# A change to a kernel

A Trainium2 kernel in raw Bass. Each change is traced through the code before it is run; then its result is given, and at the end why.

## The inputs

From the reference program:

~~~python
kernel_name = 'mk_xattn_seq_d4_seqx_r4_3fb1d8'
~~~

The reference program's inputs, by name, type and shape:

~~~text
x: float32 [16, 100, 512]
ctx_2048: float32 [16, 361, 512]
mask_Bx1xSxS2_ff0: float32 [16, 1, 100, 361]
mask_BxS2_bf1: bool [16, 361]
L0_xattn_Wq: float32 [512, 512]
L0_xattn_bq: float32 [512]
L0_xattn_Wk: float32 [512, 128]
L0_xattn_bk: float32 [128]
L0_xattn_Wv: float32 [512, 128]
L0_xattn_bv: float32 [128]
L0_xattn_Wo: float32 [512, 512]
L0_xattn_bo: float32 [512]
L0_xattn_gamma: float32 [512]
L0_xattn_beta: float32 [512]
L1_xattn_ln1_w: float32 [512]
L1_xattn_ln1_b: float32 [512]
L1_xattn_ln2_w: float32 [512]
L1_xattn_ln2_b: float32 [512]
L1_xattn_maa_x: float32 [512]
L1_xattn_maa_w1: float32 [512, 160]
L1_xattn_maa_w2: float32 [5, 32, 512]
L1_xattn_maa_stack: float32 [1, 5, 512]
L1_xattn_time_decay: float32 [512]
L1_xattn_td_w1: float32 [512, 64]
L1_xattn_td_w2: float32 [64, 512]
L1_xattn_u: float32 [32, 16, 1]
L1_xattn_Wr: float32 [512, 512]
L1_xattn_Wk: float32 [512, 512]
L1_xattn_Wv: float32 [512, 512]
L1_xattn_Wg: float32 [512, 512]
L1_xattn_Wo: float32 [512, 512]
L1_xattn_gn_w: float32 [512]
L1_xattn_gn_b: float32 [512]
L1_xattn_ffn_maa_k: float32 [512]
L1_xattn_ffn_maa_r: float32 [512]
L1_xattn_Wfk: float32 [512, 512]
L1_xattn_Wfr: float32 [512, 512]
L1_xattn_Wfv: float32 [512, 512]
L2_xattn_ln1_w: float32 [512]
L2_xattn_ln1_b: float32 [512]
L2_xattn_q_w: float32 [512, 512]
L2_xattn_q_b: float32 [512]
L2_xattn_k_w: float32 [512, 512]
L2_xattn_k_b: float32 [512]
L2_xattn_v_w: float32 [512, 512]
L2_xattn_v_b: float32 [512]
L2_xattn_cproj_w: float32 [512, 512]
L2_xattn_cproj_b: float32 [512]
L2_xattn_ln2_w: float32 [512]
L2_xattn_ln2_b: float32 [512]
L2_xattn_fc_w: float32 [512, 2048]
L2_xattn_fc_b: float32 [2048]
L2_xattn_proj_w: float32 [2048, 512]
L2_xattn_proj_b: float32 [512]
L3_xattn_ln1_w: float32 [512]
L3_xattn_ln1_b: float32 [512]
L3_xattn_ln2_w: float32 [512]
L3_xattn_ln2_b: float32 [512]
L3_xattn_maa_x: float32 [512]
L3_xattn_maa_w1: float32 [512, 160]
L3_xattn_maa_w2: float32 [5, 32, 512]
L3_xattn_maa_stack: float32 [1, 5, 512]
L3_xattn_time_decay: float32 [512]
L3_xattn_td_w1: float32 [512, 64]
L3_xattn_td_w2: float32 [64, 512]
L3_xattn_u: float32 [32, 16, 1]
L3_xattn_Wr: float32 [512, 512]
L3_xattn_Wk: float32 [512, 512]
L3_xattn_Wv: float32 [512, 512]
L3_xattn_Wg: float32 [512, 512]
L3_xattn_Wo: float32 [512, 512]
L3_xattn_gn_w: float32 [512]
L3_xattn_gn_b: float32 [512]
L3_xattn_ffn_maa_k: float32 [512]
L3_xattn_ffn_maa_r: float32 [512]
L3_xattn_Wfk: float32 [512, 512]
L3_xattn_Wfr: float32 [512, 512]
L3_xattn_Wfv: float32 [512, 512]
~~~

## The kernel

This version passes the check below. Parts that the changes do not touch are left out, as marked.

~~~python
from contextlib import ExitStack
import numpy as np
import concourse.bass as bass
from concourse import mybir
F32 = mybir.dt.float32
F32R = mybir.dt.float32r
MASK = mybir.dt.from_np(np.dtype(bool))
ALU = mybir.AluOpType
ACT = mybir.ActivationFunctionType
B, L, S, D = 16, 100, 361, 512
P = 128
C = D // P
T = B * L
NB = 2
N = NB * L
G = B // NB
E = L + 1
HS = 16
HC = P // HS
DM, DD = 32, 64
# ... lines 21 to 27 stand in the diff
        self.sem, self.per = sem, per
    def at(self, i, n=0):
        return i * self.per + n + 1
def ds(i, n):
    return bass.ds(i * n, n)
class Region:
    def __init__(self, arena, start):
        self.arena, self.at = arena, start
    def take(self, *shape):
        n = int(np.prod(shape))
        v = self.arena[:, self.at:self.at + n]
        self.at += (n + 7) // 8 * 8
        assert self.at <= ARENA, self.at
        if len(shape) == 2:
            v = v.rearrange("p (a b) -> p a b", a=shape[0])
        elif len(shape) == 3:
            v = v.rearrange("p (a b c) -> p a b c", a=shape[0], b=shape[1])
        elif len(shape) == 4:
            v = v.rearrange("p (a b c d) -> p a b c d", a=shape[0], b=shape[1], c=shape[2])
        return v
class Core:
    def __init__(self, nc, ctx, dram):
        self.nc, self.ctx, self.dram, self.signals = nc, ctx, dram, []
        self.arena = ctx.enter_context(nc.sbuf_tensor("arena", [P, ARENA], F32))
        r = Region(self.arena, 0)
        self.X = r.take(C, T)
# ... lines 54 to 56 left out
        self.heads_w = r.take(P)
# ... lines 58 to 63 left out
        self.psum = ctx.enter_context(nc.psum_tensor("psum", [P, 8, 512], F32))
        self.bank = [self.psum[:, i, :] for i in range(8)]
        self.wide = [self.psum[:, 2 * i:2 * i + 2, 0:2 * N] for i in range(4)]
# ... lines 67 to 73 left out
    def part(self, w, m, rows=P):
# ... lines 75 to 112 left out
def two(v):
    return v.rearrange("p (a b) n -> p a (b n)", a=2)
def program(nc, dram, out_dram, layers=(0, 1, 2, 3)):
    with ExitStack() as ctx:
        core = Core(nc, ctx, dram)
        shared = RwkvMemory(core)
        stack, after = [], None
# ... lines 120 to 127 left out
        def _(sp):
# ... lines 129 to 139 left out
        def _(pool):
# ... lines 141 to 143 left out
        def _(pe):
# ... lines 145 to 147 left out
        def _(dve):
# ... lines 149 to 151 left out
        def _(act):
            for layer in stack:
                layer.scalar(act)
def norm_signals(core, name, per=2):
    return [core.new_signal(f"{name}_{n}", per) for n in ("mu", "cen", "sq", "var", "lnv", "rstd", "nrm")]
class Norm:
    def __init__(self, core, told, nth, eps, mean_in, var_in):
        self.core, self.nth, self.eps = core, nth + 1, eps
        self.mean_ps, self.var_ps = (core.bank[b][:, 0:N] for b in (mean_in, var_in))
        self.mu, self.cen, self.sq, self.var, self.lnv, self.rstd, self.nrm = told
    def memory(self, r, rs=None):
        self.yc, self.s2 = r.take(C, N), r.take(C, N)
        self.rs = r.take(N) if rs is None else rs
        return self
    def pe_mean(self, pe, src, i):
        for c in range(C):
            mm = pe.matmul(self.mean_ps, self.core.mean_w, src(c), start=c == 0, stop=c == C - 1)
        mm.then_inc(self.mu.sem, 1)
# ... lines 170 to 176 left out
    def pe_var(self, pe, i):
        pe.wait_ge(self.sq.sem, self.sq.at(i, self.nth))
        for c in range(C):
            mm = pe.matmul(self.var_ps, self.core.mean_w, self.s2[:, c, :], start=c == 0,
                           stop=c == C - 1)
        mm.then_inc(self.var.sem, 1)
    def act_rstd(self, act, i):
        act.wait_ge(self.var.sem, self.var.at(i, self.nth))
        act.activation(self.rs, self.var_ps, ACT.Ln,
                       bias=self.core.epsc[:, self.eps:self.eps + 1]).then_inc(self.lnv.sem, 1)
        act.wait_ge(self.lnv.sem, self.lnv.at(i, self.nth))
        act.activation(self.rs, self.rs, ACT.Exp, scale=-0.5).then_inc(self.rstd.sem, 1)
    def scale(self, eng, i):
        eng.wait_ge(self.rstd.sem, self.rstd.at(i, self.nth))
        rs = self.rs.unsqueeze(1).broadcast_to([P, C, N])
        eng.tensor_tensor(self.yc, self.yc, rs, ALU.mult).then_inc(self.nrm.sem, 1)
    def wait_scaled(self, eng, i):
        eng.wait_ge(self.nrm.sem, self.nrm.at(i, self.nth))
def project(pe, core, w, weight, src, k_chunks=C, m_chunks=range(C)):
    for m in m_chunks:
        for k in range(k_chunks):
            mm = pe.matmul(core.part(w, m), weight[:, k, m * P:(m + 1) * P], src(k), start=k == 0,
                           stop=k == k_chunks - 1)
    return mm
# ... lines 201 to 211 stand in the diff
    ffn_v_sum=2, ffn_gated=2, group_done=1)
BACK = DM * 2
class RwkvMemory:
    def __init__(self, core):
        r = Region(core.arena, core.own)
# ... lines 217 to 224 left out
        self.vec = r.take(17, C)
# ... lines 226 to 234 left out
        self.left_early = start + 4 * q + C * 5 * DM
        self.n1 = Norm(core, norm_signals(core, "rw1", 1), 0, 0, 3, 4).memory(r)
        self.xs = r.take(C, NB, E)
        self.sx, self.xx = r.take(C, N), r.take(C, N)
# ... lines 239 to 247 stand in the diff
        self.thr = r.take(C, N)
# ... lines 249 to 258 stand in the diff
    def vec(n, c):
        j = VEC.index(n)
        return m.vec[:, j, c:c + 1]
    def wait(eng, n, i, k=0):
        eng.wait_ge(m.s[n].sem, m.s[n].at(i, k))
    def sem(n):
        return m.s[n].sem
    def xg(g):
        return X[:, :, ds(g, N)]
    def seq(v):
# ... lines 269 to 274 stand in the diff
        return psum[:, b, 0:2 * N]
    def chunk(b, j, a=0, z=P):
        return psum[a:z, b, j * N:(j + 1) * N]
    def item(n):
        cc, q, odd = n // 8, n % 8 // 2, n % 2
        return cc, q, 8 * odd + q, 2 * odd
    def sync(sp):
        n = len(m.front_spans)
# ... lines 283 to 290 stand in the diff
        wait(eng, "weights", occ + 1)
        body(base - 1, -1, front=True, rec=False, back=False, tail=False)
        wait(eng, "weights_back", occ + 1)
        body(base, 0, front=True, rec=True, back=False, tail=False)
        body(base + 1, 1, front=True, rec=True, back=True, tail=False)
        with eng.Fori(2, G - 1) as g:
            body(g + base, g, front=True, rec=True, back=True, tail=True)
        body(base + G - 1, G - 1, front=False, rec=True, back=True, tail=True)
        body(base + G, G, front=False, rec=False, back=True, tail=True)
        body(base + G + 1, G + 1, front=False, rec=False, back=False, tail=True)
# ... lines 301 to 325 stand in the diff
                    cc, q, _, t0 = item(n)
                    rv = m.ring[n % 4].rearrange("p (h c) (b e) -> p h (c b) e", h=2, b=NB)
                    for h in range(2):
                        r0 = 32 * (t0 + h)
                        mm = pe.matmul(psum[r0:r0 + 32, 6 + cc, 0:2 * N], core.red_w[:, 24 - 8 * q:56 - 8 * q],
                                       rv[:, h, :, 0:L], start=q == 0, stop=q == 3)
                mm.then_inc(sem("r_states_sum"), 1)
            def project_half(n, src, h, bank, told):
                for j in range(2):
                    for k in range(C):
                        c = 2 * h + j
                        mm = pe.matmul(chunk(bank, j), m.W[n][:, k, c * P:(c + 1) * P], src[:, k, :], start=k == 0,
                                       stop=k == C - 1)
                mm.then_inc(sem(told), 1)
            def heads(weight, src, told):
                for c in range(C):
                    mm = pe.matmul(chunk(4 + c // 2, c % 2), weight, src[:, c, :], start=True, stop=True)
                mm.then_inc(sem(told), 1)
            def mix(x):
                w, th, r0 = (m.w2, m.tha, DM * x) if x < 4 else (m.low, m.thl, BACK)
                for c in range(C):
# ... lines 347 to 377 stand in the diff
                project_half("fv", m.kk, 1, 3, "ffn_v_sum")
            if back:
                wait(pe, "head_out", b, 1)
                if front:
                    pe.wait_ge(m.n1.lnv.sem, m.n1.lnv.at(f, 1))
# ... lines 383 to 389 stand in the diff
                else:
                    wait(pe, "r", i, 1)
                    wait(pe, "ruk", i, 2)
                project_half("k", m.xm[0], 1, 2, "k_sum")
# ... lines 394 to 400 stand in the diff
                reduce(0, i)
                if tail:
                    wait(pe, "ffn_gated", t, 2)
# ... lines 404 to 416 stand in the diff
                    wait(pe, "r", i, 2)
                    wait(pe, "ruk", i, 4)
                for k in range(C):
                    pe.matmul(chunk(3, 0), m.w1[:, k, 0:P], m.xx[:, k, :], start=k == 0, stop=k == C - 1)
                for k in range(C):
# ... lines 422 to 447 stand in the diff
                wait(pe, "mix_hidden", f, 2)
                if rec:
                    wait(pe, "bonus", i, 1)
# ... lines 451 to 484 stand in the diff
                mix(3)
                wait(pe, "mixed", f, 2)
                wait(pe, "k", f, 1)
# ... lines 488 to 494 stand in the diff
                wait(pe, "decay_hidden", f, 1)
                wait(pe, "mixed", f, 3)
                project_half("v", m.xm[2], 0, 3, "v_sum")
                wait(pe, "mix_term", f, 16)
                for c in range(C):
# ... lines 500 to 506 stand in the diff
                    wait(pe, "gate", i, 2)
# ... lines 508 to 521 stand in the diff
                if front:
                    wait(pe, "r", f, 1)
                    wait(pe, "ruk", f, 2)
# ... lines 525 to 531 stand in the diff
                    wait(pe, "mix_term", f, 20)
                elif rec:
                    wait(pe, "bonus", i, 1)
                project_half("fr", m.xr2, 0, 4, "ffn_r_sum")
        turns(pe, body)
    def vector(dve):
        def body(i, g, front, rec, back, tail):
            f, b, t = i + 1, i - 1, i - 2
            def step(n):
                if not rec:
                    return
# ... lines 543 to 563 stand in the diff
                for c in range(C):
                    dve.scalar_tensor_tensor(m.xm[x][:, c, :], chunk(4 + c // 2, c % 2), vec(f"stack{x}", c),
                                             m.sx[:, c, :], ALU.add, ALU.mult).then_inc(sem("mix_term"), 1)
            def ruk(j, h, bank):
                wait(dve, "r", j, h + 1)
# ... lines 569 to 580 stand in the diff
                                         ALU.mult).then_inc(sem("gate"), 1)
            step(0)
            if front:
                if rec:
                    wait(dve, "mixed", i, 5)
                dve.tensor_copy(m.xs[:, :, :, 0], core.st[:, :, 1, ds(g + 1, NB)]).then_inc(sem("state1_in_xs"), 1)
                m.n1.dve_center(dve, xg(g + 1), f)
            step(1)
            if back:
                if tail:
                    wait(dve, "ffn_k_sum", t, 2)
                wait(dve, "r_states_sum", b, 8)
                wait(dve, "bonus", b, 1)
                dve.tensor_tensor(two(m.og), wide[3], two(m.bon), ALU.add).then_inc(sem("head_out"), 1)
            step(2)
            if tail:
                for h in range(2):
                    wait(dve, "ffn_tanh", t, h + 1)
                    wait(dve, "ffn_v_sum", t, h + 1)
                    dve.scalar_tensor_tensor(half(m.thr, h), half(m.thr, h), 1.0, full(2 + h), ALU.add,
                                             ALU.mult).then_inc(sem("ffn_gated"), 1)
            if back:
                if tail:
                    wait(dve, "ffn_r_sum", t, 2)
# ... lines 605 to 617 stand in the diff
                dve.tensor_tensor(m.oc, m.oc, m.ors, ALU.mult).then_inc(sem("head_normed"), 1)
            step(5)
            if rec:
                ruk(i, 1, 3)
            if front:
                wait(dve, "state1_in_xs", f, 1)
                wait(dve, "xa", f, 4)
                if rec:
                    wait(dve, "mix_term", i, 20)
                dve.tensor_tensor(seq(m.sx), m.xs[:, :, :, 0:L], m.xs[:, :, :, 1:E],
                                  ALU.subtract).then_inc(sem("shift"), 1)
                wait(dve, "shift", f, 1)
                for c in range(C):
# ... lines 631 to 640 stand in the diff
                    wait(dve, "ffn_squared", t, 2)
                dve.scalar_tensor_tensor(m.og2, m.oc, 0.5, m.g, ALU.mult, ALU.mult).then_inc(sem("gated"), 1)
            step(7)
# ... lines 644 to 650 stand in the diff
                dve.tensor_tensor(xg(g - 1), psum[:, 2:4, 0:2 * N].rearrange("p a (b n) -> p a b n", b=2), xg(g - 1),
                                  ALU.add).then_inc(sem("x1"), 1)
            if front:
                if rec:
                    wait(dve, "k_sum", i, 2)
                mix_term(0)
            step(9)
            if back:
                wait(dve, "x1", b, 1)
                m.n2.dve_center(dve, xg(g - 1), b)
                dve.tensor_copy(m.xs2[:, :, :, 0], core.st[:, :, 0, ds(g - 1, NB)]).then_inc(sem("state0_in_xs2"), 1)
# ... lines 662 to 679 left out
            if front:
                if rec:
                    wait(dve, "r_sum", i, 2)
                mix_term(3)
            step(12)
            if back:
                wait(dve, "state0_in_xs2", b, 1)
                wait(dve, "xc", b, 4)
                dve.tensor_tensor(seq(m.sx2), m.xs2[:, :, :, 0:L], m.xs2[:, :, :, 1:E],
                                  ALU.subtract).then_inc(sem("shift2"), 1)
                wait(dve, "shift2", b, 1)
# ... lines 691 to 700 stand in the diff
                    dve.scalar_tensor_tensor(seq(m.xr2)[:, c], seq(m.sx2)[:, c], vec("ffn_maa_r", c),
                                             m.xs2[:, c, :, 1:E], ALU.mult, ALU.add).then_inc(sem("ffn_mix"), 1)
            if front:
                if rec:
                    wait(dve, "bonus_sum", i, 1)
                ruk(f, 0, 2)
            step(14)
            if front:
                if rec:
                    wait(dve, "gate_sum", i, 2)
# ... lines 711 to 721 stand in the diff
            f, b, t = i + 1, i - 1, i - 2
# ... lines 723 to 744 stand in the diff
                    wait(act, "states", b, 16)
                wait(act, "decay_rate", i, 4)
                decay(i, 1)
            if tail:
                wait(act, "ffn_r_sum", t, 2)
                act.activation(half(m.thr, 1), full(5), ACT.Tanh, scale=0.5).then_inc(sem("ffn_tanh"), 1)
            start(1)
            if front:
                if back:
                    wait(act, "gate", b, 2)
                m.n1.act_square(act, f)
            start(2)
            if front:
                if tail:
                    act.wait_ge(m.n2.nrm.sem, m.n2.nrm.at(t, 1))
                m.n1.act_rstd(act, f)
            if back:
                if tail:
                    wait(act, "ffn_v_sum", t, 2)
                wait(act, "head_centred", b, 1)
                act.activation(m.osq, m.oc, ACT.Square).then_inc(sem("head_squares"), 1)
            start(3)
            if rec:
# ... lines 768 to 774 stand in the diff
                    wait(act, "ffn_mix", t, 8)
                act.activation(two(m.ors), wide[2], ACT.Ln, bias=core.epsc[:, 0:1]).then_inc(sem("head_log_var"), 1)
# ... lines 777 to 789 stand in the diff
                    wait(act, "r_states", b, 16)
                act.activation(half(m.r, 1), full(3), ACT.Copy).then_inc(sem("r"), 1)
            start(5)
            if back:
                wait(act, "head_normed", b, 1)
                for c in range(C):
                    act.activation(m.oc[:, c, :], m.oc[:, c, :], ACT.Identity, bias=vec("gn_b", c),
# ... lines 797 to 803 stand in the diff
            start(7)
            if front:
                wait(act, "mix_hidden_sum", f, 1)
                if rec:
                    wait(act, "mix_sum", i, 5)
                act.activation(m.tha, chunk(3, 0), ACT.Tanh).then_inc(sem("mix_hidden"), 1)
                act.activation(m.thl[BACK:BACK + DM, :], chunk(3, 1, BACK, BACK + DM), ACT.Tanh).then_inc(
# ... lines 811 to 816 left out
            if rec:
                wait(act, "gate_sum", i, 1)
                if front:
                    act.wait_ge(m.n1.var.sem, m.n1.var.at(f, 1))
                act.activation(half(m.gt, 0), full(3), ACT.Tanh, scale=0.5).then_inc(sem("gate_tanh"), 1)
            if back:
                if front:
                    act.wait_ge(m.n1.nrm.sem, m.n1.nrm.at(f, 1))
                m.n2.act_rstd(act, b)
            if front:
# ... lines 827 to 833 stand in the diff
                act.activation(half(m.gt, 1), full(2), ACT.Tanh, scale=0.5).then_inc(sem("gate_tanh"), 1)
            if back:
                m.n2.wait_scaled(act, b)
                if tail:
                    wait(act, "ffn_mix", t, 8)
                for c in range(C):
                    act.activation(m.xs2[:, c, :, 1:E], seq(m.n2.yc)[:, c], ACT.Identity, bias=vec("ln2_b", c),
                                   scale=vec("ln2_w", c)).then_inc(sem("xc"), 1)
            if front:
                wait(act, "decay_hidden_sum", f, 1)
                act.activation(m.thl[0:DD, :], chunk(3, 0, 0, DD), ACT.Tanh).then_inc(sem("decay_hidden"), 1)
# ... lines 845 to 851 stand in the diff
                for c in range(C):
                    act.activation(m.e1[:, c, :], chunk(4 + c // 2, c % 2), ACT.Exp, bias=vec("time_decay", c)).then_inc(
# ... lines 854 to 860 stand in the diff
                decay(f, 0)
                wait(act, "r_sum", f, 1)
                if rec:
                    wait(act, "r_states", i, 8)
                act.activation(half(m.r, 0), full(2), ACT.Copy).then_inc(sem("r"), 1)
            start(14)
            start(15)
            if back:
                for h in range(2):
                    wait(act, "ffn_k_sum", b, h + 1)
                    act.activation(half(m.ff, h), full(3 - h), ACT.Relu).then_inc(sem("ffn_relu"), 1)
# ... lines 872 to 875 left out
                act.activation(half(m.thr, 0), full(4), ACT.Tanh, scale=0.5).then_inc(sem("ffn_tanh"), 1)
        turns(act, body)
    def gpsimd(pool):
        def body(i, g, front, rec, back, tail):
            f = i + 1
            def add_token(x):
                wait(pool, "mix_term", f, 4 * x + 4)
                pool.tensor_tensor(seq(m.xm[x]), seq(m.xm[x]), m.xs[:, :, :, 1:E], ALU.add).then_inc(sem("mixed"), 1)
            for n in range(16):
                if rec:
                    if n % 8 == 0:
                        wait(pool, "r", i, n // 8 + 1)
# ... lines 888 to 893 stand in the diff
                if front and n == 14:
                    add_token(4)
        turns(pool, body)
    return Layer(sync, tensor, vector, scalar, gpsimd, (sem("group_done"), m.s["group_done"].at(base + G)),
                 (sem("gate_sum"), m.s["gate_sum"].at(base + G)), m.left_early,
                 (G, lambda g: (sem("group_done"), m.s["group_done"].at(g + base, 1))))
def attention(core, name, after):
    X, part, dram, bank, ident = core.X, core.part, core.dram, core.bank, core.ident
    s = lambda n, per=1: core.new_signal(name + "_" + n, per)
    gqa = name == "L0"
    KC = 1 if gqa else C
# ... lines 905 to 910 left out
    ORDER = (0, 2, 4, 6, 1, 3, 5, 7)
    scale = -1.0 / np.sqrt(D // (32 if gqa else 16))
# ... lines 913 to 920 left out
    def for_all():
        Wo = r.take(C, D)
        vec = r.take(26, C)
# ... lines 924 to 927 left out
    if not gqa:
        Wo, vec, w_end, qT, norms = for_all()
# ... lines 930 to 939 left out
    if gqa:
        left = r.at
        Wo, vec, w_end, qT, norms = for_all()
# ... lines 943 to 960 left out
    weights = s("weights", 64)
# ... lines 962 to 966 left out
    k_sum, v_sum, k_ready = s("k_sum", 2 * KC), s("v_sum", 2 * 3), s("k_ready", 2 * KC)
# ... lines 968 to 980 left out
    pairs = G // 2
# ... lines 982 to 995 left out
    TURNED = (2, 3, 4, 7) if gqa else (2, 3)
# ... lines 997 to 1006 left out
    def sync(sp):
# ... lines 1008 to 1029 left out
        if not gqa:
            sp.wait_ge(attention_ready.sem, attention_ready.at(TURNS))
            for v, n, done in ((fc, "L2_fc", fc_in), (pj, "L2_pj", proj_in)):
                src = dram[n].rearrange("p (a b) -> p a b", b=v.shape[2])
# ... lines 1034 to 1036 left out
    def tensor(pe):
# ... lines 1038 to 1046 left out
        def queries(t):
            for u in range(2):
                pe.wait_ge(q_ready[u].sem, q_ready[u].at(t))
                if gqa:
                    src = lambda k: X[:, k, bass.ds(t * (2 * N) + u * N, N)]
                else:
                    pe.wait_ge(q_normed.sem, q_normed.at(t, 4 * u + 4))
                    src = lambda k: yq[u][:, k, :]
# ... lines 1055 to 1070 left out
        def keys(t, u, c):
# ... lines 1072 to 1078 left out
            for k in range(C):
                mm = pe.matmul(bank[6 + c % 2][:, 0:S], Wk[:, k, c * P:(c + 1) * P], ctxt[u % 2][:, k, :],
                               start=k == 0, stop=k == C - 1)
            mm.then_inc(k_sum.sem, 1)
        def values(t, u, j):
# ... lines 1084 to 1094 left out
            for k in range(C):
                mm = pe.matmul(o, ctxt[u % 2][:, k, a:a + n], Wv[:, k, :], start=k == 0, stop=k == C - 1)
# ... lines 1097 to 1356 left out
    def scalar(act):
        core.wait_before(act, after)
        act.wait_ge(weights.sem, weights.at(1))
        if not gqa:
            def norm_ahead(t, first):
# ... lines 1362 to 1365 left out
                for u in range(2):
# ... lines 1367 to 1369 left out
                    for c in range(C):
                        act.activation(yq[u][:, c, :], norms[u].yc[:, c, :], ACT.Identity, bias=vec_("ln1_b", c),
                                       scale=vec_("ln1_w", c)).then_inc(q_normed.sem, 1)
# ... lines 1373 to 1375 left out
        def keys(t, u, c):
            act.wait_ge(k_sum.sem, k_sum.at(t, KC * u + c + 1))
            act.activation(kT[u % 2][:, c, :], bank[6 + c % 2][:, 0:S], ACT.Identity,
                           bias=vec_(bk, c)).then_inc(k_ready.sem, 1)
        def step(t, k, first, last):
            if k < H:
# ... lines 1382 to 1384 left out
                act.activation(pr[k % 8][0:L], sm[k % 4][0:L], ACT.Exp, bias=nmx[0:L, k:k + 1],
                               scale=-1.0, accum_out=den[0:L, k:k + 1]).then_inc(exp_ready.sem, 1)
# ... lines 1387 to 1399 left out
        with act.Fori(0, pairs) as t:
# ... lines 1401 to 1404 left out
            for u in range(2):
                norms[u].wait_scaled(act, t + behind)
                for c in range(C):
                    y = norms[u].yc[:, c, :]
                    o = X[:, c, bass.ds(t * (2 * N) + u * N, N)] if gqa else y
                    act.activation(o, y, ACT.Identity, bias=vec_(bet, c),
                                   scale=vec_(gam, c)).then_inc(norm_ready.sem, 1)
            if not gqa:
                for q in range(8):
                    act.wait_ge(fc_sum.sem, fc_sum.at(t, q + 1))
                    for m in range(4):
                        j = (q % 4) * 4 + m
                        act.activation(hid[q // 4][:, j, :], part(2 + q % 2, m), GELU,
                                       bias=vec[:, 9 + j // 4, j % 4:j % 4 + 1]).then_inc(hidden_ready.sem, 1)
# ... lines 1419 to 1438 left out
def rows(w):
    return w.reshape(-1, P, w.shape[1]).transpose(1, 0, 2)
PERM = np.arange(D).reshape(C, HC, HS).transpose(0, 2, 1).reshape(-1)
def pack(parts):
    outs = []
    for a in parts:
        a = a.reshape(a.shape[0], -1)
        n = -(-a.shape[1] // 8) * 8
        b = np.zeros((P, n), np.float32)
        b[:a.shape[0], :a.shape[1]] = a
        outs.append(b)
    return np.concatenate(outs, 1)
# ... lines 1451 to 1462 left out
    parts.append(np.stack([cols(table[k]) for k in VEC], 1))
# ... lines 1464 to 1466 left out
def constants(ctx):
    p = np.arange(P)
    ident = np.eye(P, dtype=np.float32)
    mean_w = np.full((P, P), 1 / D, np.float32)
    gmean = (p[:, None] % HC == p[None, :] % HC).astype(np.float32) / HS
    heads = (p[:, None] // HS == p[None, :] % HC).astype(np.float32)
    red = np.zeros((P, 56), np.float32)
    red[p, 24 + p // HS] = 1
    hm = (p[:, None] // 16 == np.arange(8)[None]).astype(np.float32)
    qm = (p[:, None] // 32 == np.arange(4)[None]).astype(np.float32)
# ... lines 1477 to 1485 stand in the diff
    for j, b in enumerate(vectors):
        c = b.reshape(-1, P).T
        vec[:, j, :c.shape[1]] = c
    if fc_b is not None:
        vec[:, 9:13] = fc_b.reshape(C, C, P).transpose(2, 0, 1)
    return pack([rows(q[:, q_perm]), rows(k), rows(v), rows(o[o_perm]), vec])
GQA = np.arange(D).reshape(8, 4, 16).transpose(1, 0, 2).reshape(-1)
def lay_out(inputs):
    d = {k: np.asarray(v) for k, v in inputs.items()}
    ctx = d["ctx_2048"]
# ... lines 1496 to 1498 left out
    return {
        "ctxT": np.ascontiguousarray(ctx.reshape(B, S, C, P).transpose(0, 3, 2, 1)),
        "mask0": np.ascontiguousarray(d["mask_Bx1xSxS2_ff0"].reshape(B, L, S)),
        "mask2": np.ascontiguousarray(d["mask_BxS2_bf1"]),
        "L0_w": attention_weights(w0, ("Wq", "Wk", "Wv", "Wo"), GQA, GQA,
                                  [w0["bq"][GQA], w0["bk"], w0["bv"], w0["bo"], w0["gamma"], w0["beta"]]),
        "L2_w": attention_weights(w2, ("q_w", "k_w", "v_w", "cproj_w"), same, same,
                                  [w2[n] for n in ("ln1_w", "ln1_b", "q_b", "k_b", "v_b", "cproj_b", "ln2_w", "ln2_b",
                                                   "proj_b")], w2["fc_b"]),
        "L2_fc": pack([rows(w2["fc_w"])]),
# ... lines 1509 to 1515 stand in the diff
LAYERS = (0, 1, 2, 3)
def kernel(**inputs):
    import concourse.bacc as _bacc
    from concourse.bass_utils import run_bass_kernel_spmd as _run
    nc = _bacc.Bacc("TRN2", target_bir_lowering=False, num_devices=1)
    arrays = lay_out(inputs)
    dram = {n: nc.dram_tensor(n, a.shape, mybir.dt.from_np(a.dtype), kind="ExternalInput").ap()
# ... lines 1523 to 1528 left out
~~~

## The check

Each version is built for the chip and then run in the instruction-level simulator with its race detector on. The run must end, and the outputs must be finite and agree with the reference within bounds. A version can fail by a data race, a semaphore race, a deadlock, NaN or inf, wrong values, a read of memory that it has not written, or a refusal by the build. The simulator fills memory that was never written with NaN and refuses most reads of bytes that still belong to an earlier tile. The race detector takes semaphore waits and drains, with what follows from them, as order. Queue order serves between TensorE's matmuls and transposes, except in the row-tile case below; on another engine it does not order a compute instruction's write after an earlier compute instruction's read, whatever the distance. It also counts as data races, when nothing orders them, two engines on one PSUM bank and 32-partition quadrant, reads included; two matmuls from different row tiles of one tiling mode into one bank and quadrant; and two Pool instructions in which different Q7 cores both read or both write the same 16 partitions, the cores being counted from each operand's start partition. A wait on an engine's compute instruction covers its earlier compute instructions. Most reads of SBUF or PSUM bytes last written under another tensor's name are refused, padding included.

## Change 1, to the kernel above

~~~diff
--- before.py
+++ after.py
@@ -21,7 +21,7 @@
 F = 2048
 SC = [(0, 128), (128, 128), (256, S - 256)]
 FLT = float(np.finfo(np.float32).max)
-ARENA = 51088
+ARENA = 53200
 GELU = ACT.Gelu_apprx_tanh
 class Signal:
     def __init__(self, sem, per):
@@ -201,11 +201,11 @@
 VEC = ["ln1_w", "ln1_b", "maa_x", "stack0", "stack1", "stack2", "stack3", "stack4", "time_decay", "u", "gn_w",
        "gn_b", "ln2_w", "ln2_b", "ffn_maa_k", "ffn_maa_r", "zero"]
 RWKV_SIGNALS = dict(
-    weights=16 * 5, weights_back=16 * 4, spread_in=16, spread=1, decay_zeros=2,
+    weights=16 * 5, weights_back=16 * 4, columns=3,
     state1_in_xs=1, xa=4, shift=1, xa_shifted=4, mix_hidden_sum=1, mix_hidden=2, mix_sum=5, mix_term=20, mixed=5,
-    r_sum=2, k_sum=2, v_sum=2, gate_sum=2, decay_hidden_sum=1, decay_sum=1, r=2, k=2, v=2, v_high=2, v_low=2,
+    r_sum=2, k_sum=2, v_sum=2, gate_sum=2, decay_hidden_sum=1, decay_sum=1, r=2, k=2, v=2,
     gate_tanh=2, gate=2, decay_hidden=1, decay_rate=4, decay=4, ruk=4, bonus_sum=1, bonus=1,
-    v_spread=16, ring_start=16, kv=16, states=16, r_states=16, r_states_sum=8,
+    v_spread0=32 * 8, v_spread1=32 * 8, starts=16, kv=16, states=16, r_states=16, r_states_sum=8,
     head_out=1, head_mean=1, head_centred=1, head_squares=1, head_var=1, head_log_var=1, head_rstd=1,
     head_normed=1, head_affine=4, gated=1, out_sum=2, x1=1,
     state0_in_xs2=1, xc=4, shift2=1, ffn_mix=8, ffn_k_sum=2, ffn_relu=2, ffn_squared=2, ffn_r_sum=2, ffn_tanh=2,
@@ -239,9 +239,11 @@
         self.tha, self.thl = r.take(N), r.take(N)
         self.xm = [r.take(C, N) for _ in range(5)]
         self.gt, self.e1 = self.n1.s2, self.xm[1]
-        self.r, self.k, self.v, self.g, self.bon, self.rk = (r.take(C, N) for _ in range(6))
+        self.r, self.g, self.bon, self.rk = (r.take(C, N) for _ in range(4))
+        self.k, self.v = (r.take(C, NB, E) for _ in range(2))
         self.we = r.take(2, 4, NB * E)
-        self.ring_at = r.at
+        self.spread = [r.take(2, 4, E) for _ in range(2)]
+        self.kv = core.psum[:, 0:2, :].rearrange("p a b -> p (a b)")[:, 0:2 * 4 * E]
         self.ring = [r.take(4, NB * E) for _ in range(4)]
         self.n2 = Norm(core, norm_signals(core, "rw2", 1), 0, 0, 2, 2).memory(r, self.n1.rs)
         self.xs2 = r.take(C, NB, E)
@@ -249,10 +251,6 @@
         self.og, self.ors, self.og2 = r.take(C, N), r.take(C, N), r.take(C, N)
         self.oc, self.osq = self.n2.yc, self.n2.s2
         self.sx2, self.xk2, self.xr2, self.ff, self.kk = self.ors, self.og, self.n2.yc, self.og2, self.n2.s2
-        self.v_high, self.v_low = (core.ctx.enter_context(core.nc.sbuf_tensor(n, [P, C, N], F32R))
-                                   for n in ("v_high", "v_low"))
-        self.spread_w = core.ctx.enter_context(core.nc.sbuf_tensor("spread_w", [P, 4, P], F32R))
-        self.spread_in = core.arena[:, self.ring_at:self.ring_at + 4 * P]
         self.s = {n: core.new_signal("rw_" + n, per) for n, per in RWKV_SIGNALS.items()}
 def rwkv(core, m, name, base, after):
     X, wide, dram, psum = core.X, core.wide, core.dram, core.psum
@@ -269,6 +267,8 @@
         return v.rearrange("p c (b t) -> p c b t", b=NB)
     def pairs(v, cc):
         return v[:, 2 * cc:2 * cc + 2, :].rearrange("p c (b t) -> p (c b) t", b=NB)
+    def rows(v, cc):
+        return v[:, 2 * cc:2 * cc + 2].rearrange("p c b e -> p (c b) e")
     def half(v, h):
         return v[:, 2 * h:2 * h + 2, :].rearrange("p c n -> p (c n)")
     def full(b):
@@ -283,8 +283,23 @@
         core.load_weights(sp, after, m.front_spans + m.back_spans,
                           lambda a, b: dram[name + "_w"][:, a - m.start:b - m.start],
                           lambda k: sem("weights" if k < n else "weights_back"))
-        if occ == 0:
-            sp.dma_start(m.spread_in, dram["spread"]).then_inc(sem("spread_in"), 16)
+        def spread(i, first):
+            for n in range(16):
+                cc, q, _, t0 = item(n)
+                if n % 8 == 0:
+                    wait(sp, "v", i, cc + 1)
+                if n >= 2:
+                    wait(sp, "kv", i, n - 1)
+                elif not first:
+                    wait(sp, "kv", i - 1, n + 15)
+                for h in range(2):
+                    r0 = 32 * (t0 + h) + HC * q
+                    src = rows(m.v[r0:r0 + HC], cc).rearrange("p a e -> p (a e)").unsqueeze(1)
+                    dst = m.spread[n % 2][:, h].rearrange("p a e -> p (a e)")
+                    sp.dma_start(dst, src.broadcast_to([HC, HS, 4 * E])).then_inc(sem(f"v_spread{n % 2}"), 16)
+        wait(sp, "columns", occ + 1)
+        for g in range(G):
+            spread(g + base, g == 0)
     occ = base // G
     def turns(eng, body):
         core.wait_before(eng, after)
@@ -301,25 +316,6 @@
     def tensor(pe):
         def body(i, g, front, rec, back, tail):
             f, b, t = i + 1, i - 1, i - 2
-            def spread(n):
-                if not rec:
-                    return
-                if n == 0:
-                    pe.wait_ge(sem("spread"), m.s["spread"].at(1))
-                    if back:
-                        wait(pe, "kv", b, 16)
-                else:
-                    wait(pe, "kv", i, n)
-                if n % 8 == 0:
-                    wait(pe, "v_high", i, n // 8 + 1)
-                    wait(pe, "v_low", i, n // 8 + 1)
-                cc, q, _, t0 = item(n)
-                for v, first in ((m.v_high, True), (m.v_low, False)):
-                    for h in range(2):
-                        r0 = 32 * (t0 + h)
-                        mm = pe.matmul(full(h), m.spread_w[r0:r0 + 32, q, :], half(v[r0:r0 + 32], cc), start=first,
-                                       stop=not first)
-                mm.then_inc(sem("v_spread"), 1)
             def reduce(pair, j):
                 wait(pe, "r_states", j, 2 * pair + 2)
                 for n in (2 * pair, 2 * pair + 1):
@@ -347,31 +343,26 @@
                     mm = pe.matmul(chunk(4 + c // 2, c % 2), w[r0:r0 + DM, c * P:(c + 1) * P], th[r0:r0 + DM, :],
                                    start=True, stop=True)
                 mm.then_inc(sem("mix_sum"), 1)
-            spread(0)
-            if back:
-                reduce(6, b)
-            if tail:
-                project_half("fr", m.xr2, 1, 5, "ffn_r_sum")
             if front:
                 if tail:
                     wait(pe, "ffn_relu", t, 1)
                 elif rec:
                     wait(pe, "v", i, 1)
-                    wait(pe, "v_low", i, 1)
                 m.n1.pe_mean(pe, lambda c: X[:, c, ds(g + 1, N)], f)
-            spread(1)
+            if back:
+                reduce(6, b)
             if tail:
+                project_half("fr", m.xr2, 1, 5, "ffn_r_sum")
                 wait(pe, "ffn_squared", t, 2)
                 project_half("fv", m.kk, 0, 2, "ffn_v_sum")
-            if back:
-                reduce(7, b)
             if front:
                 if tail:
                     wait(pe, "ffn_tanh", t, 1)
                 elif rec:
                     wait(pe, "mix_term", i, 20)
                 m.n1.pe_var(pe, f)
-            spread(2)
+            if back:
+                reduce(7, b)
             if tail:
                 if front:
                     pe.wait_ge(m.n1.cen.sem, m.n1.cen.at(f, 1))
@@ -383,7 +374,6 @@
                 if tail:
                     wait(pe, "ffn_tanh", t, 2)
                 heads(core.gmean_w, m.og, "head_mean")
-            spread(3)
             if rec:
                 if tail:
                     wait(pe, "ffn_gated", t, 1)
@@ -394,7 +384,6 @@
             if back:
                 wait(pe, "head_squares", b, 1)
                 heads(core.gmean_w, m.osq, "head_var")
-            spread(4)
             if rec:
                 if back:
                     wait(pe, "head_out", b, 1)
@@ -404,13 +393,17 @@
                 else:
                     pe.wait_ge(m.n1.cen.sem, m.n1.cen.at(f, 1))
                 project_half("r", m.xm[3], 1, 3, "r_sum")
-            spread(5)
             if rec:
                 wait(pe, "k", i, 2)
                 project_half("v", m.xm[2], 1, 2, "v_sum")
-            spread(6)
             if rec:
                 reduce(1, i)
+                wait(pe, "ruk", i, 4)
+                if back:
+                    wait(pe, "head_log_var", b, 1)
+                else:
+                    pe.wait_ge(m.n1.lnv.sem, m.n1.lnv.at(f, 1))
+                heads(core.heads_w, m.rk, "bonus_sum")
             if front:
                 wait(pe, "xa_shifted", f, 4)
                 if rec:
@@ -422,26 +415,16 @@
                     mm = pe.matmul(chunk(3, 1, BACK, BACK + DM), m.w1[:, k, P:P + DM], m.xx[:, k, :], start=k == 0,
                                    stop=k == C - 1)
                 mm.then_inc(sem("mix_hidden_sum"), 1)
-            if rec:
-                wait(pe, "ruk", i, 4)
-                if back:
-                    wait(pe, "head_log_var", b, 1)
-                else:
-                    pe.wait_ge(m.n1.lnv.sem, m.n1.lnv.at(f, 1))
-                heads(core.heads_w, m.rk, "bonus_sum")
-            spread(7)
             if back:
                 wait(pe, "gated", b, 1)
                 if rec:
                     wait(pe, "v", i, 2)
-                    wait(pe, "v_low", i, 2)
                 project_half("o", m.og2, 0, 2, "out_sum")
                 if front:
                     wait(pe, "mix_hidden", f, 2)
                 elif rec:
                     wait(pe, "r", i, 2)
                 project_half("o", m.og2, 1, 3, "out_sum")
-            spread(8)
             if rec:
                 reduce(2, i)
             if front:
@@ -451,34 +434,32 @@
                 mix(0)
             if back:
                 wait(pe, "x1", b, 1)
-                m.n2.pe_mean(pe, lambda c: X[:, c, ds(g - 1, N)], b)
-            spread(9)
-            if front:
-                wait(pe, "mix_term", f, 4)
-                mix(1)
             if rec:
                 if not back:
                     wait(pe, "mix_hidden", f, 2)
                 project_half("g", m.xm[4], 0, 3, "gate_sum")
-            spread(10)
+            if back:
+                m.n2.pe_mean(pe, lambda c: X[:, c, ds(g - 1, N)], b)
+            if front:
+                wait(pe, "mix_term", f, 4)
+                mix(1)
             if rec:
                 reduce(3, i)
+            if front:
+                wait(pe, "mixed", f, 1)
+                if rec:
+                    wait(pe, "gate", i, 1)
+                project_half("k", m.xm[0], 0, 3, "k_sum")
             if back:
                 m.n2.pe_var(pe, b)
             if front:
                 wait(pe, "mix_term", f, 8)
                 mix(2)
-                wait(pe, "mixed", f, 1)
-                if rec:
-                    wait(pe, "gate", i, 1)
-                project_half("k", m.xm[0], 0, 3, "k_sum")
-            spread(11)
             if rec:
                 if back:
                     pe.wait_ge(m.n2.lnv.sem, m.n2.lnv.at(b, 1))
                 else:
                     wait(pe, "v", i, 2)
-                    wait(pe, "v_low", i, 2)
                 project_half("g", m.xm[4], 1, 2, "gate_sum")
             if front:
                 wait(pe, "mix_term", f, 12)
@@ -488,7 +469,6 @@
                 for k in range(C):
                     mm = pe.matmul(chunk(3, 0, 0, DD), m.td1[:, k, :], m.xm[1][:, k, :], start=k == 0, stop=k == C - 1)
                 mm.then_inc(sem("decay_hidden_sum"), 1)
-            spread(12)
             if rec:
                 reduce(4, i)
             if front:
@@ -500,7 +480,6 @@
                     mm = pe.matmul(chunk(4 + c // 2, c % 2), m.low[0:DD, c * P:(c + 1) * P], m.thl[0:DD, :], start=True,
                                    stop=True)
                 mm.then_inc(sem("decay_sum"), 1)
-            spread(13)
             if front:
                 wait(pe, "mixed", f, 4)
                 if rec:
@@ -508,14 +487,12 @@
                 project_half("r", m.xm[3], 0, 2, "r_sum")
                 wait(pe, "decay_rate", f, 4)
                 mix(4)
-            spread(14)
             if rec:
                 reduce(5, i)
             if back:
                 wait(pe, "ffn_mix", b, 4)
                 if front:
                     wait(pe, "v", f, 1)
-                    wait(pe, "v_low", f, 1)
                 elif rec:
                     wait(pe, "gate", i, 1)
                 project_half("fk", m.xk2, 0, 3, "ffn_k_sum")
@@ -525,7 +502,6 @@
                 elif rec:
                     wait(pe, "gate", i, 2)
                 project_half("fk", m.xk2, 1, 2, "ffn_k_sum")
-            spread(15)
             if back:
                 wait(pe, "ffn_mix", b, 8)
                 if front:
@@ -543,21 +519,23 @@
                 cc, _, _, _ = item(n)
                 if n % 8 == 0:
                     wait(dve, "k", i, cc + 1)
+                wait(dve, "starts", i, n + 1)
+                if n:
+                    wait(dve, "states", i, n)
+                elif back:
+                    wait(dve, "states", b, 16)
+                kb = rows(m.k, cc).rearrange("p a e -> p (a e)").unsqueeze(1).broadcast_to([P, 2, 4 * E])
+                dve.tensor_tensor(m.kv.rearrange("p (h x) -> p h x", h=2), kb,
+                                  m.spread[n % 2].rearrange("p h a e -> p h (a e)"), ALU.mult).then_inc(sem("kv"), 1)
+                wait(dve, "kv", i, n + 1)
                 if n >= 4:
                     wait(dve, "r_states_sum", i, (n - 4) // 2 + 1)
                 elif back:
                     wait(dve, "r_states_sum", b, n // 2 + 7)
-                wait(dve, "v_spread", i, n + 1)
-                kb = pairs(m.k, cc).unsqueeze(1).broadcast_to([P, 2, 2 * NB, L])
-                vb = psum[:, 0:2, 0:2 * N].rearrange("p h (a t) -> p h a t", t=L)
-                dst = m.ring[n % 4].rearrange("p (h c) (b e) -> p h (c b) e", h=2, b=NB)[:, :, :, 1:E]
-                dve.tensor_tensor(dst, kb, vb, ALU.mult).then_inc(sem("kv"), 1)
-                wait(dve, "kv", i, n + 1)
-                wait(dve, "ring_start", i, n + 1)
                 if n % 8 == 0:
                     wait(dve, "decay", i, 2 * cc + 2)
-                flat = m.ring[n % 4].rearrange("p j e -> p (j e)")
-                dve.tensor_tensor_scan(flat, m.we[:, cc].rearrange("p j e -> p (j e)"), flat, 0.0,
+                dve.tensor_tensor_scan(m.ring[n % 4].rearrange("p j e -> p (j e)"),
+                                       m.we[:, cc].rearrange("p j e -> p (j e)"), m.kv, 0.0,
                                        ALU.mult, ALU.add).then_inc(sem("states"), 1)
             def mix_term(x):
                 wait(dve, "mix_sum", f, x + 1)
@@ -569,12 +547,8 @@
                 wait(dve, "k", j, h + 1)
                 for n in range(2):
                     c = 2 * h + n
-                    dve.scalar_tensor_tensor(m.rk[:, c, :], chunk(bank, n), vec("u", c), m.k[:, c, :],
-                                             ALU.mult, ALU.mult).then_inc(sem("ruk"), 1)
-            def v_low(j, h, bank):
-                wait(dve, "v", j, h + 1)
-                dve.tensor_tensor(half(m.v_low, h), full(bank), half(m.v_high[:].bitcast(F32), h),
-                                  ALU.subtract).then_inc(sem("v_low"), 1)
+                    dve.scalar_tensor_tensor(seq(m.rk)[:, c], chunk(bank, n).rearrange("p (b t) -> p b t", b=NB),
+                                             vec("u", c), m.k[:, c, :, 1:E], ALU.mult, ALU.mult).then_inc(sem("ruk"), 1)
             def gate(h, bank):
                 wait(dve, "gate_tanh", i, h + 1)
                 dve.scalar_tensor_tensor(half(m.g, h), half(m.gt, h), 1.0, full(bank), ALU.add,
@@ -605,13 +579,13 @@
                 wait(dve, "head_out", b, 1)
                 wait(dve, "head_mean", b, 1)
                 dve.tensor_tensor(two(m.oc), two(m.og), wide[2], ALU.subtract).then_inc(sem("head_centred"), 1)
+            if front:
+                m.n1.scale(dve, f)
             step(3)
             if tail:
                 wait(dve, "ffn_gated", t, 2)
                 dve.scalar_tensor_tensor(xg(g - 2), m.thr, 0.5, xg(g - 2), ALU.mult, ALU.add).then_inc(
                     sem("group_done"), 1)
-            if front:
-                m.n1.scale(dve, f)
             step(4)
             if back:
                 wait(dve, "head_rstd", b, 1)
@@ -631,10 +605,6 @@
                     dve.scalar_tensor_tensor(seq(m.xx)[:, c], seq(m.sx)[:, c], vec("maa_x", c), m.xs[:, c, :, 1:E],
                                              ALU.mult, ALU.add).then_inc(sem("xa_shifted"), 1)
             step(6)
-            if rec:
-                if back:
-                    wait(dve, "v_spread", b, 16)
-                v_low(i, 1, 2)
             if back:
                 wait(dve, "head_affine", b, 4)
                 if tail:
@@ -644,7 +614,10 @@
             if rec:
                 wait(dve, "v", i, 2)
                 wait(dve, "bonus_sum", i, 1)
-                dve.tensor_tensor(two(m.bon), wide[2], two(m.v), ALU.mult).then_inc(sem("bonus"), 1)
+                dve.tensor_tensor(two(m.bon).rearrange("p a (x t) -> p a x t", t=L),
+                                  wide[2].rearrange("p a (x t) -> p a x t", t=L),
+                                  m.v.rearrange("p (a c) b e -> p a (c b) e", a=2)[:, :, :, 1:E],
+                                  ALU.mult).then_inc(sem("bonus"), 1)
             step(8)
             if back:
                 wait(dve, "out_sum", b, 2)
@@ -691,10 +664,6 @@
                 for c in range(C):
                     dve.scalar_tensor_tensor(seq(m.xk2)[:, c], seq(m.sx2)[:, c], vec("ffn_maa_k", c),
                                              m.xs2[:, c, :, 1:E], ALU.mult, ALU.add).then_inc(sem("ffn_mix"), 1)
-            if front:
-                if rec:
-                    wait(dve, "v_spread", i, 8)
-                v_low(f, 0, 3)
             step(13)
             if back:
                 for c in range(C):
@@ -711,11 +680,10 @@
                 mix_term(4)
             step(15)
         core.wait_before(dve, after)
-        if occ == 0:
-            dve.wait_ge(sem("spread_in"), m.s["spread_in"].at(1))
-            dve.tensor_copy(m.spread_w[:].rearrange("p j n -> p (j n)"), m.spread_in).then_inc(sem("spread"), 1)
         wait(dve, "weights", occ + 1)
-        dve.memset(m.we.rearrange("p c j (b e) -> p (c j b) e", b=NB)[:, :, 0:1], 0.0).then_inc(sem("decay_zeros"), 2)
+        dve.memset(m.we.rearrange("p c j (b e) -> p (c j b) e", b=NB)[:, :, 0:1], 0.0).then_inc(sem("columns"), 1)
+        dve.memset(m.k.rearrange("p c b e -> p (c b) e")[:, :, 0:1], 1.0).then_inc(sem("columns"), 1)
+        dve.memset(m.v.rearrange("p c b e -> p (c b) e")[:, :, 0:1], 0.0).then_inc(sem("columns"), 1)
         turns(dve, body)
     def scalar(act):
         def body(i, g, front, rec, back, tail):
@@ -723,22 +691,19 @@
             def start(n):
                 if not rec:
                     return
-                if n >= 4:
-                    wait(act, "r_states_sum", i, (n - 4) // 2 + 1)
-                elif back:
-                    wait(act, "r_states_sum", b, n // 2 + 7)
+                wait(act, f"v_spread{n % 2}", i, 32 * (n // 2 + 1))
                 cc, _, j0, _ = item(n)
-                dst = m.ring[n % 4].rearrange("p (h c) (b e) -> p h c b e", h=2, b=NB)[:, :, :, :, 0]
+                dst = m.spread[n % 2].rearrange("p h (c b) e -> p h c b e", b=NB)[:, :, :, :, 0]
                 src = m.s0[:, 2 * cc:2 * cc + 2, j0:j0 + 5:4, ds(g, NB)].rearrange("p c h b -> p h c b")
-                act.activation(dst, src, ACT.Copy).then_inc(sem("ring_start"), 1)
+                act.activation(dst, src, ACT.Copy).then_inc(sem("starts"), 1)
             def decay(j, cc):
                 for h in range(2):
                     dst = m.we[:, cc, 2 * h:2 * h + 2].rearrange("p c (b e) -> p (c b) e", b=NB)[:, :, 1:E]
                     act.activation(dst, pairs(m.e1, cc), ACT.Exp, scale=-1.0).then_inc(sem("decay"), 1)
             def evict_v(j, h, bank):
                 wait(act, "v_sum", j, h + 1)
-                act.activation(half(m.v_high[:], h), full(bank), ACT.Copy).then_inc(sem("v_high"), 1)
-                act.activation(half(m.v, h), full(bank), ACT.Copy).then_inc(sem("v"), 1)
+                act.activation(rows(m.v, h)[:, :, 1:E], full(bank).rearrange("p (a t) -> p a t", t=L),
+                               ACT.Copy).then_inc(sem("v"), 1)
             start(0)
             if rec:
                 if back:
@@ -768,7 +733,15 @@
                 wait(act, "k_sum", i, 2)
                 if back:
                     wait(act, "kv", b, 16)
-                act.activation(half(m.k, 1), full(2), ACT.Copy).then_inc(sem("k"), 1)
+                act.activation(rows(m.k, 1)[:, :, 1:E], full(2).rearrange("p (a t) -> p a t", t=L),
+                               ACT.Copy).then_inc(sem("k"), 1)
+            if front:
+                m.n1.wait_scaled(act, f)
+                if rec:
+                    wait(act, "mixed", i, 5)
+                for c in range(C):
+                    act.activation(m.xs[:, c, :, 1:E], seq(m.n1.yc)[:, c], ACT.Identity, bias=vec("ln1_b", c),
+                                   scale=vec("ln1_w", c)).then_inc(sem("xa"), 1)
             if back:
                 wait(act, "head_var", b, 1)
                 if tail:
@@ -777,13 +750,6 @@
                 wait(act, "head_log_var", b, 1)
                 act.activation(m.ors, m.ors, ACT.Exp, scale=-0.5).then_inc(sem("head_rstd"), 1)
             start(4)
-            if front:
-                m.n1.wait_scaled(act, f)
-                if rec:
-                    wait(act, "mixed", i, 5)
-                for c in range(C):
-                    act.activation(m.xs[:, c, :, 1:E], seq(m.n1.yc)[:, c], ACT.Identity, bias=vec("ln1_b", c),
-                                   scale=vec("ln1_w", c)).then_inc(sem("xa"), 1)
             if rec:
                 wait(act, "r_sum", i, 2)
                 if back:
@@ -797,7 +763,8 @@
                                    scale=vec("gn_w", c)).then_inc(sem("head_affine"), 1)
             if rec:
                 if back:
-                    wait(act, "v_spread", b, 16)
+                    wait(act, "v_spread0", b, 32 * 8)
+                    wait(act, "v_spread1", b, 32 * 8)
                     wait(act, "bonus", b, 1)
                 evict_v(i, 1, 2)
             start(6)
@@ -827,7 +794,8 @@
                 wait(act, "k_sum", f, 1)
                 if rec:
                     wait(act, "kv", i, 8)
-                act.activation(half(m.k, 0), full(3), ACT.Copy).then_inc(sem("k"), 1)
+                act.activation(rows(m.k, 0)[:, :, 1:E], full(3).rearrange("p (a t) -> p a t", t=L),
+                               ACT.Copy).then_inc(sem("k"), 1)
             start(11)
             if rec:
                 wait(act, "gate_sum", i, 2)
@@ -845,7 +813,8 @@
             start(12)
             if front:
                 if rec:
-                    wait(act, "v_spread", i, 8)
+                    wait(act, "v_spread0", i, 32 * 4)
+                    wait(act, "v_spread1", i, 32 * 4)
                     wait(act, "bonus", i, 1)
                 evict_v(f, 0, 3)
                 wait(act, "decay_sum", f, 1)
@@ -854,7 +823,7 @@
                         sem("decay_rate"), 1)
             start(13)
             if front:
-                wait(act, "decay_zeros", occ + 1)
+                wait(act, "columns", occ + 1)
                 wait(act, "decay_rate", f, 4)
                 if rec:
                     wait(act, "states", i, 8)
@@ -888,6 +857,10 @@
                     sv = m.ring[n % 4].rearrange("p (h c) (b e) -> p h (c b) e", h=2, b=NB)[:, :, :, 0:L]
                     rb = pairs(m.r, n // 8).unsqueeze(1).broadcast_to([P, 2, 2 * NB, L])
                     wait(pool, "states", i, n + 1)
+                    if n < 15:
+                        wait(pool, "kv", i, n + 2)
+                    elif front:
+                        wait(pool, "kv", f, 1)
                     pool.tensor_tensor(sv, sv, rb, ALU.mult).then_inc(sem("r_states"), 1)
                 if front and 8 <= n < 12:
                     add_token(n - 8)
@@ -1477,9 +1450,6 @@
     eps = np.broadcast_to(np.array([1e-5, 1e-6], np.float32), (P, 2))
     st = ctx[:, 0:2].reshape(B, 2, C, P).transpose(3, 2, 1, 0)
     return pack([ident, mean_w, gmean, heads, red, hm, qm, eps, st])
-def spread():
-    p, q = np.arange(P), np.arange(4)
-    return pack([(p[:, None, None] % 32 == HC * q[:, None] + p // HS).astype(np.float32)])
 def attention_weights(w, names, q_perm, o_perm, vectors, fc_b=None):
     q, k, v, o = (w[n] for n in names)
     vec = np.zeros((P, 26, C), np.float32)
@@ -1509,7 +1479,6 @@
         "L2_pj": pack([rows(w2["proj_w"])]),
         "xT": np.ascontiguousarray(d["x"].reshape(T, C, P).transpose(2, 1, 0)).reshape(P, C * T),
         "const": constants(ctx),
-        "spread": spread(),
         "L1_w": rwkv_weights(d, 1, ctx),
         "L3_w": rwkv_weights(d, 3, ctx),
     }
~~~

### Trace

1. Hunks, in order.
- `ARENA` goes from 51088 to 53200 floats.
- Signals: `spread_in`, `spread`, `decay_zeros`, `v_high`, `v_low`, `v_spread` and `ring_start` go; `columns=3`, `v_spread0/1=256` and `starts=16` come.
- Memory: `k` and `v` become `[C, NB, E]`, two `spread` buffers are added, `kv` is laid over PSUM banks 0 and 1, and three separate SBUF tensors go.
- Helper `rows`. SP issues 32 broadcast DMAs per group.
- PE: `spread(n)` is removed; `pe_mean`, `pe_var`, `reduce(6/7)`, `bonus_sum`, gate half 0 and k half 0 move.
- DVE: `step` multiplies into PSUM and scans from there; `ruk` and `bonus` use new shapes; `v_low` goes; `n1.scale` moves up; three column memsets.
- ACT: `start` writes column 0 of `spread`; `k`/`v` evictions are strided; the `xs` eviction moves up.
- Pool: one more wait on `kv` per item. The host `spread` array goes.

2. Space in bytes. Before: 51088·4 = 204352, plus 2·3200 for `v_high`/`v_low`, plus 2048 for `spread_w`, gives 212800. After: 53200·4 = 212800. The totals match. Inside the region, `k` and `v` grow by 8 floats each and the two spreads take 808 each: 1632 more floats against 2112 added. Closed.

3. Semaphore base. `at(i, n)` is `i*per + n + 1`, yet `wait(dve, "kv", i, n + 1)` directly follows item n's increment. `weights.at(1)` is 65 for 64 increments. So counts start from 1, set in left-out lines. With that, `wait(act, "v_spread0", i, 32 * (n // 2 + 1))` means both DMAs of every same-parity item up to n: 2·16 each, eight items, 256 per group. `columns` at `occ + 1` means all three memsets. Counts agree.

4. DMA contents. `item(n)` gives q and t0 = 2·odd. The source is eight partitions at `32*(t0+h)+8*q`, each repeated 16 times, 404 floats. The removed weight selected `p % 32 == 8*q + m//16`, the same row for output m. The source is `[8, 16, 404]` with step 0 in the middle, the destination `[128, 404]`; element counts are both 51712 and the order is the same. Does the middle dimension step partitions? No, the step is 0, and a source may repeat by the Trainium skill's DMA page. The destination names each element once. Whether the builder wants equal shapes is not shown.

5. Arithmetic. `k` column 0 is 1.0, so `kv` column 0 equals `s0` written by `start`. `we` column 0 is 0, so the scan restarts there at `s0`. Columns 1..100 are k·v. The `kv` order h, (c b), e matches the ring's (h c) (b e). Same recurrence as before.

6. PSUM legality. `kv` is 808 fp32 over banks 0 and 1. DVE writes 4-byte elements; the scan reads `we` from SBUF and only `kv` from PSUM, one PSUM input. With `full(0)` and `full(1)` gone from PE, the printed uses of banks are 2 to 7 (n1: 3, 4; n2: 2), so only DVE touches 0 and 1 here. The preceding layer's use is ordered by `core.wait_before(dve, after)`.

7. DVE hazards. Item n writes `kv` after `states` n, the prior scan; the scan waits `kv` n+1. Group boundary: `states` b,16. Ring slot: `r_states_sum` (n-4)//2+1, as before. First `k` column read after its memset, same engine: `kv` waits `starts`, which follows `v_spread0`, issued by SP after `wait(sp, "columns", occ + 1)`. A true chain, not queue order.

8. Spread reuse. SP for n = 2 waits `kv` i,1 (item 0); n = 15 waits 14 (item 13); n = 0 of a later group waits `kv` i-1,15 (item 14), n = 1 waits 16. That multiply had waited `starts`, so ACT's column write is covered too. Can two items share the count? Item n+2 is issued only after `kv` n+1, hence after ACT saw item n whole. For `g == 0` in L3 the `columns` wait follows DVE's layer wait.

9. `v` overwrite. `evict_v(i, 1, 2)` waits both spread counts at b,256; `evict_v(f, 0, 3)` waits both at i,128, items 0..7. The bonus read is covered by `bonus`. `ruk` reads of `k` precede the `kv` counts that guard the evictions. `rk` is guarded by `bonus_sum`.

10. PE banks after removal. `bonus_sum` writes 4 and 5 after `head_log_var` b or `n1.lnv`; `mix(0)` waits `bonus`. Gate half 0 writes bank 3 after `x1` or `mix_hidden`. k half 0 waits `gate` i,1. Gate half 1 in bank 2 waits `n2.lnv`. `reduce(0, i)` follows `head_out` b. Removing `v_low` readers removes only their own waits.

11. Cycles, group start. Could Pool's last wait `kv` f,1 lock the next group? DVE item 0 increments `kv` before its wait for `r_states_sum` b,7; `reduce(6, b)` needs `r_states` b,14, so Pool item 13 and `kv` b,15. Item 2 needs `r_states_sum` b,8, so item 15 and `kv` f,1, already given. `pe_var` before `reduce(7, b)` needs `n1.sq`, made by ACT before `start(2)` from the centring after step 0. No cycle.

12. Middle. `bonus_sum` before the hidden mix needs `ruk` i,4, made after step 5 and before the shift. Step 6 needs `reduce(1)`: Pool item 3 and `kv` i,5, step 4. Step 8 needs `reduce(2)`: item 5, `kv` i,7.

13. k half 0 now precedes `n2.pe_var`. It needs `mixed` f,1, so Pool item 8 and `kv` i,10, step 9, which needs `start(9)`. ACT's `n2.act_rstd` sits at line 825; counting back, starts 8 to 10 can only lie in left-out 811 to 816, before it. It also needs `gate` i,1; `gate(0, 3)` and `n2.scale` both lie in left-out 662 to 679. ACT makes the gate tanh ahead of `n2.act_rstd`, consistent with gate first, but the DVE order is unseen. If scale came first, this would be a cycle.

14. Late items. `mixed` f,2/3/4 need `kv` i,11/12/13, steps 10 to 12. `start(11)` follows k's eviction, available by then; `start(12)` follows `decay_hidden`, needing only f,2. `reduce(5)` needs `kv` 13, and step 14 then passes. `mixed` f,5 waits step 15 and is first needed next body. The last group has `front` false, so item 15 adds no wait.

15. Moved `xs` eviction: it waits `n1.nrm` from the scale before step 3, whose `rstd` comes before ACT's head squares. No loop. Next-layer weights on SP are merely later; nothing in this layer waits for them.

16. Weighing. No fault is established. The riskiest new access is the DMA refill of `spread[n % 2]`, closed by `wait(sp, "kv", i, n - 1)` and its `i - 1` form. What stays open is the unseen order of gate and scale on DVE, and the builder's taste for the DMA shapes. A pass is the forecast.

Verdict before the run: it passes the check (chance of passing: 77 in 100).

### Result

The version passed the check. It also gave the right result on a Trainium2 chip.

## Why change 1 passed

A near version failed with a data race:

~~~text
RaceCondition: Single-core race (core 0)
WRITE(psum) without proper synchronization with prior op READ(psum) which is DVE instruction #2645, but this WRITE is only synchronized with DVE instructions through #2644.
Prior Instruction I-10897 : DVE TensorScalarPtr wait:S[rw_decay]>=3 out=[dt.float32@arena_set+43176:[[53200, 128], [1, 808]]] in=[dt.float32@arena_set+39944:[[53200, 128], [1, 808]], 0, dt.float32@psum_set:[[4096, 128], [1, 808]]] op0=AluOpType.mult reverse0=False op1=AluOpType.add reverse1=False apply_transpose=False is_tensor_scalar_addr=False is_scalar_tensor_tensor=True is_tensor_tensor_scan=True negate_second_output=False  update:S[rw_states]++1
[cut]
~~~

From that version to this one:

~~~diff
--- before.py
+++ after.py
@@ -521,4 +521,8 @@
                     wait(dve, "k", i, cc + 1)
                 wait(dve, "starts", i, n + 1)
+                if n:
+                    wait(dve, "states", i, n)
+                elif back:
+                    wait(dve, "states", b, 16)
                 kb = rows(m.k, cc).rearrange("p a e -> p (a e)").unsqueeze(1).broadcast_to([P, 2, 4 * E])
                 dve.tensor_tensor(m.kv.rearrange("p (h x) -> p h x", h=2), kb,
~~~

The new risk is that every item shares one `kv` buffer in PSUM banks 0 and 1. Item n+1's multiply writes all 808 elements that item n's scan reads. `wait(dve, "states", i, n)` holds the multiply until the prior scan has signalled, and `wait(dve, "states", b, 16)` does so across groups.

The near version lacks exactly these waits. Its message names a DVE scan reading 808 PSUM elements (#2645) and a WRITE ordered with DVE only through #2644. The scan waits `S[rw_decay]>=3`, which fits item 0 of the first group, so the writer is likely item 1's `kv` multiply, and #2644 likely item 0's own multiply, covered by `wait(dve, "kv", i, n + 1)`. The deciding rule is the check's: outside TensorE, queue order does not order a compute instruction's write after an earlier compute instruction's read.

Before the change the product went into `m.ring[n % 4]`, guarded by `r_states_sum`, and banks 0 and 1 were refilled by PE after `wait(pe, "kv", i, n)`. Neither covers a scan reading PSUM. The spread buffers are held by `wait(sp, "kv", i, n - 1)` and its `i - 1` form.

The trace in hindsight. The forecast was right. Step 7 decided it: "Item n writes `kv` after `states` n, the prior scan", with `states` b,16 at the group boundary; the near run shows that this wait is needed. The sums recount: 212800 bytes on both sides, 51712 elements on both sides of the DMA, 256 per spread semaphore. Step 13 rested on left-out lines for the order of `gate(0, 3)` and `n2.scale`; the pass settles that no cycle exists there. Step 4's doubt about unequal DMA shapes is settled too: the builder took them and the copy gave right values. Step 3 inferred the starting count of 1. Step 16 named the spread refill as riskiest, while the near run broke at `kv`.

To carry over. When a product moves from rotating slots into a single buffer that another instruction of the same engine reads, check that the next write comes after a wait that covers that reader (on its own semaphore, or on one from which its completion follows) or after a drain, across the loop boundary as well; a wait on the earlier writer does not cover the reader.
